# A change to a kernel

A Trainium2 kernel in raw Bass. Each change is traced through the code before it is run; then its result is given, and at the end why.

## The inputs

The reference program's inputs, by name, type and shape:

~~~text
x: float32 [8, 64, 256]
ctx_1024: float32 [8, 1024, 256]
mask_BxS2_bf1: bool [8, 1024]
L0_xattn_cos: float32 [1024, 32]
L0_xattn_sin: float32 [1024, 32]
L0_xattn_ln_lat_g: float32 [256]
L0_xattn_ln_lat_b: float32 [256]
L0_xattn_ln_ctx_g: float32 [256]
L0_xattn_ln_ctx_b: float32 [256]
L0_xattn_Wq: float32 [256, 1024]
L0_xattn_Wkv: float32 [256, 2048]
L0_xattn_Wo: float32 [1024, 256]
L0_xattn_bo: float32 [256]
L0_attn_Wq1: float32 [256, 256]
L0_attn_Wq2: float32 [256, 256]
L0_attn_Wk1: float32 [256, 256]
L0_attn_Wk2: float32 [256, 256]
L0_attn_Wv: float32 [512, 256]
L0_attn_Wc: float32 [256, 512]
L0_attn_gn_w: float32 [32]
L0_attn_gn_b: float32 [32]
L0_attn_gamma: float32 [32]
L0_attn_lq1: float32 [16, 1, 1]
L0_attn_lk1: float32 [16, 1, 1]
L0_attn_lq2: float32 [16, 1, 1]
L0_attn_lk2: float32 [16, 1, 1]
L0_ffn_w1_w: float32 [1024, 256]
L0_ffn_w1_s: float32 [1024]
L0_ffn_w2_w: float32 [1024, 256]
L0_ffn_w2_s: float32 [1024]
L0_ffn_h1_w: float32 [1024, 1024]
L0_ffn_h1_s: float32 [1024]
L0_ffn_h2_w: float32 [1024, 1024]
L0_ffn_h2_s: float32 [1024]
L0_ffn_w3_w: float32 [256, 1024]
L0_ffn_w3_s: float32 [256]
L1_xattn_g_x: float32 [256]
L1_xattn_b_x: float32 [256]
L1_xattn_g_l: float32 [256]
L1_xattn_b_l: float32 [256]
L1_xattn_Wq: float32 [256, 1024]
L1_xattn_Wkv: float32 [256, 2048]
L1_xattn_Wout: float32 [1024, 256]
L1_xattn_g_o: float32 [256]
L1_xattn_b_o: float32 [256]
L1_attn_Wq: float32 [256, 1024]
L1_attn_bq: float32 [1024]
L1_attn_Wkv: float32 [256, 256]
L1_attn_bkv: float32 [256]
L1_attn_Wo: float32 [1024, 256]
L1_ffn_gate_w: float32 [32, 256]
L1_ffn_gate_bias: float32 [32]
L1_ffn_expert_gate: float32 [32, 128, 256]
L1_ffn_expert_up: float32 [32, 128, 256]
L1_ffn_expert_down: float32 [32, 256, 128]
L1_ffn_shared_gate: float32 [256, 256]
L1_ffn_shared_up: float32 [256, 256]
L1_ffn_shared_down: float32 [256, 256]
~~~

## The kernel

This version passes the check below. Parts that the changes do not touch are left out, as marked.

~~~python
from contextlib import ExitStack
import numpy as np
import concourse.bass as bass
from concourse import mybir
F32 = mybir.dt.float32
F32R = mybir.dt.float32r
U8 = mybir.dt.uint8
ALU = mybir.AluOpType
ACT = mybir.ActivationFunctionType
AX = mybir.AxisListType
P = 128
B, N, S, D = 8, 64, 1024, 256
T = B * N
TT = T // P
KD = D // P
KT = S // P
H, DH = 16, 64
PAIRS = H * DH // P
STEPS = 2 * PAIRS
ITERS = B // 2
EPS = 1e-5
MASKED = -1e30
# ... lines 23 to 27 left out
class Chain:
    def __init__(self, engine, sem):
        self.engine, self.sem, self.base, self.n = engine, sem, 0, 0
# ... lines 31 to 40 left out
class Scope:
    def __init__(self, nc, name):
        self.nc, self.name, self.stack, self.sems = nc, name, ExitStack(), []
        self.opened = ExitStack()
# ... lines 45 to 60 left out
    def sb(self, name, shape, dt=F32):
        return self.stack.enter_context(self.nc.sbuf_tensor(f"{self.name}_{name}", shape, dt))
    def ps(self, name, shape, dt=F32):
        return self.stack.enter_context(self.nc.psum_tensor(f"{self.name}_{name}", shape, dt))
    def sem(self, name):
        self.sems.append(self.stack.enter_context(self.nc.semaphore(f"{self.name}_{name}")))
        return self.sems[-1]
# ... lines 68 to 77 left out
        last = v.bn_stats(n.stats[:, t, :], src[:, t, 0:D])
# ... lines 79 to 94 left out
        last = v.tensor_scalar(dst[:, t, 0:D], src[:, t, 0:D], n.mean[:, t:t + 1], n.rstd[:, t:t + 1],
                               ALU.subtract, ALU.mult)
# ... lines 97 to 99 left out
def phase_setup(nc, g, i):
    with Scope(nc, "setup") as sc:
        loaded, zeroed, done = sc.sem("loaded"), sc.sem("zeroed"), sc.sem("done")
# ... lines 103 to 115 left out
def phase_queries(nc, g, i, layer, wq, gain, shift):
    rope = layer == 0
    with Scope(nc, f"q{layer}") as sc:
# ... lines 119 to 122 left out
        zT = sc.sb("zT", [P, KD, T])
        qT, qrT = sc.sb("qT", [P, PAIRS, T]), sc.sb("qrT", [P, PAIRS, T])
        n = norm_tensors(sc, "n", TT)
        tps = sc.ps("tps", [P, KD, T])
        qps = sc.ps("qps", [P, 2, T])
        w_loaded, g_loaded = sc.sem("w_loaded"), sc.sem("g_loaded")
        chain_sem, stored = sc.sem("chain"), sc.sem("stored")
# ... lines 130 to 165 left out
        def _(a):
            norm_root(a, n, 1)
            norm_root(a, n, 2)
            for k in range(KD):
                a.wait_ge(turned, k + 1)
                a.activation(zT[:, k, :], tps[:, k, :], ACT.Copy).then_inc(turned_copied, 1)
# ... lines 172 to 181 left out
        def _(pe):
# ... lines 183 to 190 left out
            for p in range(PAIRS):
                if p >= 2:
                    pe.wait_ge(taken, p - 1)
                    if rope:
                        pe.wait_ge(taken_rot, p - 1)
                for k in range(KD):
# ... lines 197 to 214 stand in the diff
def need(engine, sem, value):
    if not isinstance(value, int) or value > 0:
        engine.wait_ge(sem, value)
def three(pe, out, left, right, start, stop):
    (lh, ll), (rh, rl) = left, right
    pe.matmul(out, lh, rh, start=start, stop=False)
    pe.matmul(out, lh, rl, start=False, stop=False)
    return pe.matmul(out, ll, rh, start=False, stop=stop)
class Context:
# ... lines 224 to 230 stand in the diff
        self.hiT, self.loT = ([sc.sb(f"ctxT_{k}{u}", [P, KD, tiles * P], F32R) for u in range(2)] for k in ("hi", "lo"))
        self.tps = sc.ps("tps", [P, KD, 2 * P])
        if layer == 0:
            self.n = norm_tensors(sc, "n", KT)
        self.loaded, self.tables = sc.sem("ctx_loaded"), sc.sem("tables_loaded")
        self.empty, self.applied, self.affine = sc.sem("empty"), sc.sem("applied"), sc.sem("affine")
        self.turned, self.turned_hi, self.turned_lo = sc.sem("turned"), sc.sem("turned_hi"), sc.sem("turned_lo")
        self.gained = sc.sem("gained")
        self.rows_hi, self.rows_lo = sc.sem("rows_hi"), sc.sem("rows_lo")
# ... lines 240 to 248 stand in the diff
        for u in range(2):
            pool.memset(self.hi[u][:, :, D:D + 2].bitcast(F32), 1.0)
            last = pool.memset(self.lo[u][:, :, D:D + 2].bitcast(F32), 0.0)
# ... lines 252 to 258 stand in the diff
        norm_stats(v, chain, self.n, self.raw, KT)
    def apply(self, v, chain, nth):
        g = self.g
        if self.layer == 0:
            n = self.n
            v.wait_ge(n.std_ready, nth + 1)
            chain(v.reciprocal(n.rstd[:, :], n.std[:, :]))
            v.tensor_copy(g.ctx_mean[:, nth, :], n.mean[:, :])
            v.tensor_copy(g.ctx_rstd[:, nth, :], n.rstd[:, :])
            mean, rstd = n.mean[:, :], n.rstd[:, :]
        else:
# ... lines 270 to 280 stand in the diff
        pool.tensor_tensor(tiles, tiles, self.shift[:, None, :].to_broadcast(wide), ALU.add).then_inc(self.affine, 1)
    def leading_rows(self, a, nth, u):
        a.wait_ge(self.affine, (KT // 2) * (nth + 1))
        a.activation(self.hi[u][:, :, 0:D], self.raw[:, :, :], ACT.Copy).then_inc(self.rows_hi, 1)
    def rest_rows(self, pool, nth, u):
# ... lines 286 to 302 stand in the diff
        a.activation(self.hiT[u][:, :, cols], of, ACT.Copy).then_inc(self.turned_hi, 1)
    def rest_turned(self, v, nth, u, r):
        cols, of = self.turned_cols(r)
        v.wait_ge(self.turned_hi, self.rounds * nth + r + 1)
# ... lines 307 to 326 stand in the diff
        a.activation(pr[:, :, :], pr[:, :, :], ACT.Exp).then_inc(self.exped, 1)
        need(a, self.summed, e - 1)
        a.wait_ge(self.exped, e + 1)
        a.activation(self.ph[j % 2][:, :, :], pr[:, :, :], ACT.Copy).then_inc(self.led, 1)
    def rest(self, engine, pr, it, j):
        engine.wait_ge(self.led, it * STEPS + j + 1)
        engine.tensor_tensor(self.pl[j % 2][:, :, :], pr[:, :, :], self.ph[j % 2][:, :, :].bitcast(F32),
                             ALU.subtract).then_inc(self.rested, 1)
    def sums(self, pe, it, j):
        e, u, ctx = it * STEPS + j, j // PAIRS % 2, self.ctx
        pe.wait_ge(self.rested, e + 1)
        need(pe, self.normed, e)
        if j % PAIRS == 0:
            pe.wait_ge(ctx.rows_lo, it * 2 + j // PAIRS + 1)
        for kt in range(ctx.tiles):
            last = three(pe, self.ups[:, 0:D + 2], (self.ph[j % 2][:, kt, :], self.pl[j % 2][:, kt, :]),
                         (ctx.hi[u][:, kt, :], ctx.lo[u][:, kt, :]), kt == 0, kt == ctx.tiles - 1)
        last.then_inc(self.summed, 1)
    def invert(self, v, it, j):
        e = it * STEPS + j
        v.wait_ge(self.summed, e + 1)
        need(v, self.normed, e - 1)
        v.reciprocal(self.inv[:, j % 2:j % 2 + 1], self.ups[:, D:D + 1]).then_inc(self.inverted, 1)
    def normalise(self, a, it, j):
        e = it * STEPS + j
# ... lines 352 to 384 stand in the diff
        of = of.rearrange("p h (b n) -> p h b n", n=N)
        for half in range(2):
            part = slice(DH * half, DH * half + DH)
            sp.dma_start(to[part, :, half * N:half * N + N], of[part, :, nth, :]).then_inc(loaded, 16)
# ... lines 389 to 396 left out
def phase_cross0(nc, g, i):
    CLIP, LAST = 11.0, 3
    with Scope(nc, "c0") as sc:
        wk_hi, wk_lo = (sc.sb(f"wk_{k}", [P, KD, H * DH], F32R) for k in ("hi", "lo"))
        wv = sc.sb("wv", [P, KD, H * DH])
        cos, sin = sc.sb("cos", [P, S]), sc.sb("sin", [P, S])
        qd = [sc.sb(f"qd{u}", [P, PAIRS, P]) for u in range(2)]
        qrd = [sc.sb(f"qrd{u}", [P, PAIRS, P]) for u in range(2)]
# ... lines 405 to 416 stand in the diff
        block = sc.block()
        @block.sync
        def _(sp):
            def blocks(nth, u):
                load_blocks(sp, ((qd[u], g.q), (qrd[u], g.qr)), blocks_loaded[u], s.scored, nth)
# ... lines 422 to 424 left out
            sp.dma_start(wk, rows(i.l0_wk)).then_inc(s.wk_loaded, 16)
# ... lines 426 to 429 left out
            sp.dma_start(wv[:, :, :], rows(i.l0_wv)).then_inc(s.wv_loaded, 16)
# ... lines 431 to 449 left out
        def _(v):
# ... lines 451 to 456 left out
            def clip(it, j):
                v.wait_ge(s.scored, it * STEPS + j + 1)
                need(v, w.rested, it * STEPS + j)
                v.tensor_scalar(pr[:, :, :], sps[:, :, :], CLIP, -CLIP, ALU.min, ALU.max).then_inc(s.clipped, 1)
            def step(it, j):
                nth, u, p = it * 2 + j // PAIRS + 1, (j // PAIRS + 1) % 2, j % PAIRS
                more = there(it, j + PAIRS)
# ... lines 464 to 475 left out
                if there(it, j - 1):
                    w.invert(v, it, j - 1)
            v.wait_ge(ctx.tables, 32)
            ctx.statistics(v, chain, 0)
            ctx.apply(v, chain, 0)
            v.wait_ge(s.wk_hi, 1)
            v.tensor_tensor(wk_lo[:, :, :], wk, wk_hi[:, :, :].bitcast(F32), ALU.subtract).then_inc(s.wk_lo, 1)
            for r in range(ctx.rounds):
# ... lines 484 to 490 stand in the diff
                nth, u, p = it * 2 + j // PAIRS + 1, (j // PAIRS + 1) % 2, j % PAIRS
                more = there(it, j + PAIRS)
# ... lines 493 to 501 stand in the diff
                    ctx.leading_turned(a, nth, u, p - 2)
                if there(it, j):
                    w.exp(a, pr, s.clipped, it, j)
                if there(it, j - 1):
                    w.normalise(a, it, j - 1)
            norm_root(a, ctx.n, 1)
            a.wait_ge(s.wk_loaded, 16)
            a.activation(wk_hi[:, :, :], wk, ACT.Copy).then_inc(s.wk_hi, 1)
# ... lines 510 to 516 stand in the diff
                e, u, p = it * STEPS + j, j // PAIRS % 2, j % PAIRS
                if p == 0:
                    pe.wait_ge(ctx.turned_lo, (it * 2 + j // PAIRS + 1) * ctx.rounds)
                need(pe, s.roped, e)
                cols = slice(p * P, (p + 1) * P)
                for half in range(2):
                    part = slice(half * 512, half * 512 + 512)
# ... lines 524 to 527 left out
            def scores(it, j):
                e, u, p = it * STEPS + j, j // PAIRS % 2, j % PAIRS
                if p == 0:
                    pe.wait_ge(blocks_loaded[u], (it + j // STEPS + 1) * 64)
                pe.wait_ge(s.roped, e + 1)
                need(pe, s.clipped, e)
                for kt in range(KT):
                    cols = slice(kt * P, kt * P + P)
                    pe.matmul(sps[:, kt, :], kc[j % 2][:, cols], qd[u][:, p, :], start=True, stop=False)
                    last = pe.matmul(sps[:, kt, :], ks[j % 2][:, cols], qrd[u][:, p, :], start=False, stop=True)
                last.then_inc(s.scored, 1)
            def step(it, j):
                nth, p = it * 2 + j // PAIRS + 1, j % PAIRS
                if there(it, j + 1):
                    keys(it, j + 1)
# ... lines 543 to 551 stand in the diff
                    w.sums(pe, it, j - 1)
            for r in range(ctx.rounds):
                ctx.turn(pe, 0, r)
# ... lines 555 to 561 stand in the diff
        ops = sc.ps("ops", [P, TT, 512])
        loaded, biased, out_done = sc.sem("loaded"), sc.sem("biased"), sc.sem("out_done")
        block = sc.block()
        @block.sync
        def _(sp):
            sp.dma_start(wo[:, :, :], rows(i.l0_wo)).then_inc(loaded, 16)
            sp.dma_start(bo[:, :], i.l0_bo).then_inc(loaded, 16)
        @block.vector
        def _(v):
            v.wait_ge(loaded, 32)
            v.tensor_tensor(g.x_tok[:, :, :], g.x_tok[:, :, :], bo[:, None, :].to_broadcast([P, TT, D]),
                            ALU.add).then_inc(biased, 1)
# ... lines 574 to 578 left out
        def _(pe):
            pe.wait_ge(loaded, 32)
# ... lines 581 to 588 left out
    m.tps = [sc.ps(f"{name}_tps{k}", [P, T]) for k in range(KD)]
    m.normed, m.turned, m.copied = (sc.sem(f"{name}_{k}") for k in ("normed", "turned", "copied"))
# ... lines 591 to 605 left out
def phase_attn0(nc, g, i):
    HS, HH = 16, 8
# ... lines 608 to 610 left out
    with Scope(nc, "a0") as sc:
        wqk = sc.sb("wqk", [P, 4, KD, D])
        wv, wc = sc.sb("wv", [P, KD, 2 * D]), sc.sb("wc", [P, C4, D])
# ... lines 614 to 627 left out
        sps = [sc.ps(f"sps{u}", [P, 2, HH, N]) for u in range(2)]
# ... lines 629 to 661 left out
        def _(v):
# ... lines 663 to 671 left out
            for b in range(B):
                v.wait_ge(s.projected, 8 + b + 1)
                src = pps[b % 2].rearrange("p (h c e) -> p h c e", c=2, e=32)
                for c in range(2):
                    part = slice(N * c, N * c + N)
# ... lines 677 to 710 left out
            wide = [P, C4 * B, N]
# ... lines 712 to 818 left out
def phase_ffn0(nc, g, i):
    F = 1024
    M = F // P
    with Scope(nc, "f0") as sc:
# ... lines 823 to 876 left out
        def _(pe):
# ... lines 878 to 889 left out
            for layer, (w, src, loaded, ready) in enumerate(((h1, ha, s.h1_loaded, s.hidden), (h2, hb, s.h2_loaded, s.gelued))):
                pe.wait_ge(loaded, 16)
# ... lines 892 to 902 left out
            for t in range(TT):
# ... lines 904 to 908 left out
                    last = pe.matmul(up[t % 2][:, 0:D], ha[:, k, t * P:(t + 1) * P], w3[:, k, :],
                                     start=(k == 0), stop=(k == M - 1))
# ... lines 911 to 941 stand in the diff
            sp.dma_start(ctx.shift[:, :], i.l1_ctx_b).then_inc(ctx.tables, 16)
            sp.dma_start(mask8[:, :, :], i.mask).then_inc(ctx.tables, 16)
            sp.wait_ge(s.zeroed, 1)
            blocks(0, 0)
            sp.dma_start(wk[:, :, :], rows(i.l1_wkT)).then_inc(s.w_loaded, 16)
            sp.dma_start(wv[:, :, :], rows(i.l1_wv)).then_inc(s.w_loaded, 16)
            load_batches(sp, ctx, blocks)
        @block.gpsimd
        def _(pool):
            ctx.constants(pool)
# ... lines 952 to 1112 stand in the diff
        res, resn = sc.sb("res", [P, TT, D]), sc.sb("resn", [P, TT, D])
        n = norm_tensors(sc, "n", TT)
        ops = sc.ps("ops", [P, TT, 512])
        loaded, chain_sem, out_done = sc.sem("loaded"), sc.sem("chain"), sc.sem("out_done")
        block = sc.block()
        @block.sync
        def _(sp):
            sp.dma_start(wo[:, :, :], rows(i.l1_wo)).then_inc(loaded, 16)
            sp.dma_start(og[:, :], i.l1_out_g).then_inc(loaded, 16)
            sp.dma_start(ob[:, :], i.l1_out_b).then_inc(loaded, 16)
        @block.vector
        def _(v):
# ... lines 1125 to 1131 left out
            wide = [P, TT, D]
            v.wait_ge(loaded, 48)
# ... lines 1134 to 1147 left out
def phase_attn1(nc, g, i):
    HN, HD = 8, P
    UNITS = TT
    HP = HN // 2
    with Scope(nc, "a1") as sc:
# ... lines 1153 to 1164 left out
        sps = [sc.ps(f"sps{u}", [P, 2, HP, N]) for u in range(2)]
# ... lines 1166 to 1178 left out
        def _(v):
# ... lines 1180 to 1204 left out
            def normalise(unit):
                v.wait_ge(s.exped, unit + 1)
                of = sm[unit % 2]
                chain(v.tensor_reduce(su[:, :, :], of[:, :, :, :], AX.X, ALU.add))
                chain(v.reciprocal(rs[:, :, :], su[:, :, :]))
                v.tensor_tensor(of[:, :, :, :], of[:, :, :, :], rs[:, :, :, None].to_broadcast([P, 2, HP, N]),
                                ALU.mult).then_inc(s.probs, 1)
# ... lines 1212 to 1220 left out
        def _(a):
            turned_norm_scalar(a, m)
            def exp(unit):
                a.wait_ge(s.shifted, unit + 1)
                a.activation(sm[unit % 2][:, :, :, :], sm[unit % 2][:, :, :, :], ACT.Exp).then_inc(s.exped, 1)
# ... lines 1226 to 1239 left out
        def _(pe):
# ... lines 1241 to 1260 left out
            def scores(unit):
                if unit >= 2:
                    pe.wait_ge(s.shifted, unit - 1)
                for b in range(2):
                    for h in range(HP):
                        q = qT[:, 2 * unit + b, 2 * h:2 * h + 2, :].rearrange("p h n -> p (h n)")
                        last = pe.matmul(sps[unit % 2][:, b, h, :], q, kT[:, 2 * unit + b, :], start=True, stop=True)
                last.then_inc(s.scored, 1)
# ... lines 1269 to 1296 left out
def phase_experts(nc, g, i):
    E, GROUPS, PER, TOP_GROUPS = EXPERTS, 4, EXPERTS // 4, 2
    ALL = E + 2
    RING = 4
    with Scope(nc, "e1") as sc:
# ... lines 1302 to 1304 left out
        score, choice, masked, left = (sc.sb(k, [P, TT, E]) for k in ("score", "choice", "masked", "left"))
        best = sc.sb("best", [P, TT, GROUPS, 8])
        gsum, rank, gmask = (sc.sb(k, [P, TT, GROUPS]) for k in ("gsum", "rank", "gmask"))
        more, same = sc.sb("more", [P, TT, GROUPS, GROUPS]), sc.sb("same", [P, TT, GROUPS, GROUPS])
# ... lines 1309 to 1317 left out
        loaded = [sc.sem(f"loaded{u}") for u in range(RING)]
# ... lines 1319 to 1337 left out
        def _(v):
# ... lines 1339 to 1349 left out
            wide = [P, TT, GROUPS, GROUPS]
# ... lines 1351 to 1381 left out
            def add(e, u):
# ... lines 1383 to 1459 left out
def build(nc, i, o, only=range(6)):
    with Scope(nc, "g") as sc:
# ... lines 1462 to 1466 left out
        g.lat = nc.dram_tensor("lat", (B, N, D), F32, kind="Internal").ap()
# ... lines 1468 to 1470 left out
                g.zT = sx.sb("zT", [P, PAIRS, T])
# ... lines 1472 to 1480 left out
                g.zT = sx.sb("zT", [P, PAIRS, T])
# ... lines 1482 to 1488 left out
def laid_out(a):
    wide = lambda v: np.ascontiguousarray(np.broadcast_to(v, (P, v.shape[-1])))
# ... lines 1491 to 1551 left out
~~~

## The check

Each version is built for the chip and then run in the instruction-level simulator with its race detector on. The run must end, and the outputs must be finite and agree with the reference within bounds. A version can fail by a data race, a semaphore race, a deadlock, NaN or inf, wrong values, a read of memory that it has not written, or a refusal by the build. The simulator fills memory that was never written with NaN and refuses most reads of bytes that still belong to an earlier tile. The race detector takes semaphore waits and drains, with what follows from them, as order. Queue order serves between TensorE's matmuls and transposes, except in the row-tile case below; on another engine it does not order a compute instruction's write after an earlier compute instruction's read, whatever the distance. It also counts as data races, when nothing orders them, two engines on one PSUM bank and 32-partition quadrant, reads included; two matmuls from different row tiles of one tiling mode into one bank and quadrant; and two Pool instructions in which different Q7 cores both read or both write the same 16 partitions, the cores being counted from each operand's start partition. A wait on an engine's compute instruction covers its earlier compute instructions. Most reads of SBUF or PSUM bytes last written under another tensor's name are refused, padding included.

## Change 1, to the kernel above

~~~diff
--- before.py
+++ after.py
@@ -197,18 +197,18 @@
                     last = pe.matmul(qps[:, p % 2, :], w[:, k, p * P:(p + 1) * P], zT[:, k, :],
                                      start=(k == 0), stop=(k == KD - 1))
                 last.then_inc(projected, 1)
-def pipelined(engine, step, lead, chain=None, per_iteration=0):
+def pipelined(engine, step, lead, steps, chain=None, per_iteration=0):
     for j in range(lead):
         step(0, j)
     before = chain.n if chain else 0
     with engine.Fori(0, ITERS - 1) as it:
         if chain:
             chain.enter(it, per_iteration)
-        for j in range(lead, lead + STEPS):
+        for j in range(lead, lead + steps):
             step(it, j)
         if chain:
             chain.leave(before, per_iteration, ITERS - 1)
-    for j in range(lead, lead + STEPS):
+    for j in range(lead, lead + steps):
         step(ITERS - 1, j)
 def there(it, j):
     return not isinstance(it, int) or 0 <= STEPS * it + j < B * PAIRS
@@ -224,7 +224,8 @@
     def __init__(self, g, i, layer, sc):
         self.g, self.i, self.layer = g, i, layer
         self.tiles = tiles = KT + layer
-        self.rounds = -(-tiles // 2)
+        self.first = layer
+        self.rounds = KT // 2 + layer
         self.raw = sc.sb("raw", [P, tiles, D])
         self.gain, self.shift = sc.sb("gain", [P, D]), sc.sb("shift", [P, D])
         self.hi, self.lo = ([sc.sb(f"ctx_{k}{u}", [P, tiles, D + 2], F32R) for u in range(2)] for k in ("hi", "lo"))
@@ -240,9 +241,9 @@
     def load(self, sp, nth):
         need(sp, self.turned, self.rounds * nth)
         need(sp, self.rows_lo, nth)
-        sp.dma_start(self.raw[:, 0:KT, :], self.i.ctx[nth].rearrange("(p k) d -> p k d", k=KT)).then_inc(self.loaded, 16)
+        sp.dma_start(self.raw[:, self.first:, :], self.i.ctx[nth].rearrange("(p k) d -> p k d", k=KT)).then_inc(self.loaded, 16)
         if self.layer:
-            sp.dma_start(self.raw[0:N, KT, :], self.g.lat[nth]).then_inc(self.loaded, 16)
+            sp.dma_start(self.raw[0:N, 0, :], self.g.lat[nth]).then_inc(self.loaded, 16)
     def wait_loaded(self, engine, nth):
         engine.wait_ge(self.loaded, 16 * (1 + self.layer) * (nth + 1))
     def constants(self, pool):
@@ -252,7 +253,7 @@
         last.then_inc(self.empty, 1)
         pool.wait_ge(self.empty, 1)
         if self.layer:
-            pool.memset(self.raw[N:P, KT, :], 0.0).then_inc(self.empty, 1)
+            pool.memset(self.raw[N:P, 0, :], 0.0).then_inc(self.empty, 1)
             pool.wait_ge(self.empty, 2)
     def statistics(self, v, chain, nth):
         self.wait_loaded(v, nth)
@@ -270,11 +271,12 @@
             self.wait_loaded(v, nth)
             mean, rstd = g.ctx_mean[:, nth, :], g.ctx_rstd[:, nth, :]
         for t in range(KT):
-            last = v.tensor_scalar(self.raw[:, t, :], self.raw[:, t, :], mean[:, t:t + 1], rstd[:, t:t + 1],
+            tile = self.raw[:, self.first + t, :]
+            last = v.tensor_scalar(tile, tile, mean[:, t:t + 1], rstd[:, t:t + 1],
                                    ALU.subtract, ALU.mult)
         last.then_inc(self.applied, 1)
     def shifts(self, pool, nth, r):
-        wide, tiles = [P, 2, D], self.raw[:, 2 * r:2 * r + 2, :]
+        wide, tiles = [P, 2, D], self.raw[:, self.first + 2 * r:self.first + 2 * r + 2, :]
         pool.wait_ge(self.applied, nth + 1)
         pool.tensor_tensor(tiles, tiles, self.gain[:, None, :].to_broadcast(wide), ALU.mult).then_inc(self.gained, 1)
         pool.wait_ge(self.gained, (KT // 2) * nth + r + 1)
@@ -286,17 +288,23 @@
         pool.wait_ge(self.rows_hi, nth + 1)
         pool.tensor_tensor(self.lo[u][:, :, 0:D], self.raw[:, :, :], self.hi[u][:, :, 0:D].bitcast(F32),
                            ALU.subtract).then_inc(self.rows_lo, 1)
+    def turned_tiles(self, r):
+        start = self.first + 2 * (r - self.first)
+        return range(max(start, 0), start + 2)
     def turn(self, pe, nth, r):
-        pe.wait_ge(self.affine, (KT // 2) * nth + min(r + 1, KT // 2))
+        if r < self.first:
+            pe.wait_ge(self.applied, nth + 1)
+        else:
+            pe.wait_ge(self.affine, (KT // 2) * nth + r - self.first + 1)
         need(pe, self.turned_lo, self.rounds * nth + r)
         for k in range(KD):
-            for c in range(min(2, self.tiles - 2 * r)):
-                last = pe.transpose(self.tps[:, k, c * P:c * P + P], self.raw[:, 2 * r + c, k * P:(k + 1) * P],
+            for c, t in enumerate(self.turned_tiles(r)):
+                last = pe.transpose(self.tps[:, k, c * P:c * P + P], self.raw[:, t, k * P:(k + 1) * P],
                                     self.g.ident[:, :])
         last.then_inc(self.turned, 1)
     def turned_cols(self, r):
-        width = P * min(2, self.tiles - 2 * r)
-        return slice(2 * r * P, 2 * r * P + width), self.tps[:, :, 0:width]
+        tiles = self.turned_tiles(r)
+        return slice(tiles[0] * P, (tiles[-1] + 1) * P), self.tps[:, :, 0:len(tiles) * P]
     def leading_turned(self, a, nth, u, r):
         cols, of = self.turned_cols(r)
         a.wait_ge(self.turned, self.rounds * nth + r + 1)
@@ -307,20 +315,18 @@
         v.tensor_tensor(self.loT[u][:, :, cols], of, self.hiT[u][:, :, cols].bitcast(F32),
                         ALU.subtract).then_inc(self.turned_lo, 1)
 class Weighted:
-    def __init__(self, g, sc, ctx, wv, zT, zps):
-        self.g, self.ctx, self.wv, self.zT, self.zps = g, ctx, wv, zT, zps
+    def __init__(self, g, sc, ctx, wv, uT, uTps, zps):
+        self.g, self.ctx, self.wv, self.uT, self.uTps, self.zps = g, ctx, wv, uT, uTps, zps
+        self.zT = g.zT
         tiles = ctx.tiles
         self.ph, self.pl = ([sc.sb(f"p{k}{u}", [P, tiles, P], F32R) for u in range(2)] for k in "hl")
         self.inv = sc.sb("inv", [P, 2])
         self.un = [sc.sb(f"un{u}", [P, D]) for u in range(2)]
-        self.uT = [sc.sb(f"uT{u}", [P, KD, P]) for u in range(2)]
         self.ups = sc.ps("ups", [P, 512])
-        self.uTps = sc.ps("uTb", [P, 512])[:, 0:KD * P].rearrange("p (k q) -> p k q", k=KD)
-        for_sem = lambda k: sc.sem(k)
-        self.exped, self.led, self.rested = for_sem("exped"), for_sem("led"), for_sem("rested")
-        self.summed, self.inverted, self.normed = for_sem("summed"), for_sem("inverted"), for_sem("normed")
-        self.sumsT, self.sumsT_copied = for_sem("sumsT"), for_sem("sumsT_copied")
-        self.valued, self.valued_copied = for_sem("valued"), for_sem("valued_copied")
+        self.exped, self.led, self.rested = sc.sem("exped"), sc.sem("led"), sc.sem("rested")
+        self.summed, self.inverted, self.normed = sc.sem("summed"), sc.sem("inverted"), sc.sem("normed")
+        self.sumsT, self.sumsT_copied = sc.sem("sumsT"), sc.sem("sumsT_copied")
+        self.valued, self.valued_copied = sc.sem("valued"), sc.sem("valued_copied")
     def exp(self, a, pr, ready, it, j):
         e = it * STEPS + j
         a.wait_ge(ready, e + 1)
@@ -352,33 +358,37 @@
         a.wait_ge(self.inverted, e + 1)
         need(a, self.sumsT, e - 1)
         a.activation(self.un[j % 2][:, :], self.ups[:, 0:D], ACT.Copy, scale=self.inv[:, j % 2:j % 2 + 1]).then_inc(self.normed, 1)
-    def turn_sums(self, pe, it, j):
-        e = it * STEPS + j
-        pe.wait_ge(self.normed, e + 1)
+    def turn_sums(self, pe, it, first, count):
+        e = it * STEPS + first
+        pe.wait_ge(self.normed, e + count)
         need(pe, self.sumsT_copied, e)
-        for k in range(KD):
-            last = pe.transpose(self.uTps[:, k, :], self.un[j % 2][:, k * P:(k + 1) * P], self.g.ident[:, :])
-        last.then_inc(self.sumsT, 1)
-    def copy_sumsT(self, a, it, j):
-        e = it * STEPS + j
-        a.wait_ge(self.sumsT, e + 1)
-        need(a, self.valued, e - 1)
-        a.activation(self.uT[j % 2][:, :, :], self.uTps, ACT.Copy).then_inc(self.sumsT_copied, 1)
-    def values(self, pe, it, j):
-        e, p = it * STEPS + j, j % PAIRS
-        pe.wait_ge(self.sumsT_copied, e + 1)
+        for c in range(count):
+            for k in range(KD):
+                last = pe.transpose(self.uTps[:, c, k, :], self.un[(first + c) % 2][:, k * P:(k + 1) * P], self.g.ident[:, :])
+        last.then_inc(self.sumsT, count)
+    def copy_sumsT(self, a, it, first, count):
+        e = it * STEPS + first
+        a.wait_ge(self.sumsT, e + count)
+        need(a, self.valued, e - count * (len(self.uT) - 1))
+        a.activation(self.uT[first // count % len(self.uT)][:, :, :, :], self.uTps, ACT.Copy).then_inc(self.sumsT_copied, count)
+    def values(self, pe, it, first, count):
+        e = it * STEPS + first
+        pe.wait_ge(self.sumsT_copied, e + count)
         need(pe, self.valued_copied, e)
-        for k in range(KD):
-            last = pe.matmul(self.zps, self.wv[:, k, p * P:(p + 1) * P], self.uT[j % 2][:, k, :],
-                             start=(k == 0), stop=(k == KD - 1))
-        last.then_inc(self.valued, 1)
-    def copy_values(self, a, it, j):
-        zTb = self.zT[:, :, :].rearrange("p h (b n) -> p h b n", n=N)
-        a.wait_ge(self.valued, it * STEPS + j + 1)
+        for c in range(count):
+            p = (first + c) % PAIRS
+            for k in range(KD):
+                last = pe.matmul(self.zps[:, c, :], self.wv[:, k, p * P:(p + 1) * P],
+                                 self.uT[first // count % len(self.uT)][:, c, k, :], start=(k == 0), stop=(k == KD - 1))
+        last.then_inc(self.valued, count)
+    def copy_values(self, a, it, first, count):
+        zTb, p = self.zT[:, :, :].rearrange("p h (b n) -> p h b n", n=N), first % PAIRS
+        a.wait_ge(self.valued, it * STEPS + first + count)
         for half in range(2):
             part = slice(DH * half, DH * half + DH)
-            last = a.activation(zTb[part, j % PAIRS, it * 2 + j // PAIRS, :], self.zps[part, half * N:half * N + N], ACT.Copy)
-        last.then_inc(self.valued_copied, 1)
+            last = a.activation(zTb[part, p:p + count, it * 2 + first // PAIRS, :],
+                                self.zps[part, :, half * N:half * N + N], ACT.Copy)
+        last.then_inc(self.valued_copied, count)
 def load_blocks(sp, pairs, loaded, scored, nth):
     need(sp, scored, PAIRS * (nth - 1))
     for to, of in pairs:
@@ -405,12 +415,14 @@
         kc = [sc.sb(f"kc{u}", [P, S]) for u in range(2)]
         ks = [sc.sb(f"ks{u}", [P, S]) for u in range(2)]
         pr = sc.sb("pr", [P, KT, P])
-        zT, wk = g.zT, g.zT[:, 0:4, :].rearrange("p (k a) t -> p k (a t)", k=KD)
+        wk = g.zT[:, 0:4, :].rearrange("p (k a) t -> p k (a t)", k=KD)
         ctx = Context(g, i, 0, sc)
         kps = sc.ps("kps", [P, S])
         sps = sc.ps("sps", [P, KT, P])
-        zb = sc.ps("zb", [P, 512])
-        w = Weighted(g, sc, ctx, wv, zT, zb[:, 0:P])
+        uTb, zb = sc.ps("uTb", [P, 512]), sc.ps("zb", [P, 512])
+        uT = [sc.sb(f"uT{u}", [P, 1, KD, P]) for u in range(2)]
+        w = Weighted(g, sc, ctx, wv, uT, uTb[:, 0:KD * P].rearrange("p (c k q) -> p c k q", c=1, k=KD),
+                     zb[:, 0:P].rearrange("p (c q) -> p c q", c=1))
         s = Names(**{name: sc.sem(name) for name in (
             "wk_loaded wk_hi wk_lo wv_loaded rope_loaded chain zeroed keys roped scored clipped").split()})
         blocks_loaded = [sc.sem(f"blocks_loaded{u}") for u in range(2)]
@@ -484,7 +496,7 @@
                 ctx.rest_turned(v, 0, 0, r)
             v.wait_ge(s.rope_loaded, 32)
             rope(0, 0)
-            pipelined(v, step, LAST, chain, 2 * 4)
+            pipelined(v, step, LAST, STEPS, chain, 2 * 4)
         @block.scalar
         def _(a):
             def step(it, j):
@@ -493,9 +505,9 @@
                 if p == 0 and more:
                     norm_root(a, ctx.n, nth + 1)
                 if there(it, j - 3):
-                    w.copy_values(a, it, j - 3)
+                    w.copy_values(a, it, j - 3, 1)
                 if there(it, j - 2):
-                    w.copy_sumsT(a, it, j - 2)
+                    w.copy_sumsT(a, it, j - 2, 1)
                 if p == 4 and more:
                     ctx.leading_rows(a, nth, u)
                 if 2 <= p <= 5 and more:
@@ -510,7 +522,7 @@
             for r in range(ctx.rounds):
                 ctx.leading_turned(a, 0, 0, r)
             ctx.leading_rows(a, 0, 0)
-            pipelined(a, step, LAST)
+            pipelined(a, step, LAST, STEPS)
         @block.tensor
         def _(pe):
             def keys(it, j):
@@ -543,9 +555,9 @@
                 if there(it, j):
                     scores(it, j)
                 if there(it, j - 3):
-                    w.values(pe, it, j - 3)
+                    w.values(pe, it, j - 3, 1)
                 if there(it, j - 2):
-                    w.turn_sums(pe, it, j - 2)
+                    w.turn_sums(pe, it, j - 2, 1)
                 if 2 <= p <= 5 and there(it, j + PAIRS):
                     ctx.turn(pe, nth, p - 2)
                 if there(it, j - 1):
@@ -555,7 +567,7 @@
             pe.wait_ge(s.wk_lo, 1)
             pe.wait_ge(s.wv_loaded, 16)
             keys(0, 0)
-            pipelined(pe, step, LAST)
+            pipelined(pe, step, LAST, STEPS)
 def phase_out0(nc, g, i):
     with Scope(nc, "o0") as sc:
         wo, bo = sc.sb("wo", [P, PAIRS, D]), sc.sb("bo", [P, D])
@@ -911,31 +923,39 @@
                 last.then_inc(s.out_done, 1)
 def phase_cross1(nc, g, i):
     K9 = KT + 1
-    LAST = 4
+    QQ = 2 * P
+    CHUNKS = (K9 + 1) // 2
+    BANKS = 3
+    PER_BATCH = PAIRS // 2
+    PER_ITER = 2 * PER_BATCH
+    LAST = 2
     with Scope(nc, "c1") as sc:
         wk, wv = sc.sb("wk", [P, PAIRS, D]), sc.sb("wv", [P, KD, H * DH])
         mask8, maskb = sc.sb("mask8", [P, B, KT], U8), sc.sb("maskb", [P, B, K9])
         qd = [sc.sb(f"qd{u}", [P, PAIRS, P]) for u in range(2)]
-        qh, ql = ([sc.sb(f"q{k}{u}", [P, KD, P], F32R) for u in range(2)] for k in "hl")
-        pr = [sc.sb(f"pr{u}", [P, K9, P]) for u in range(2)]
-        top = [sc.sb(f"top{u}", [P, P]) for u in range(2)]
-        peak = sc.sb("peak", [P, 1])
-        peaks = [sc.sb(f"peaks{u}", [P, P]) for u in range(2)]
+        qh, ql = ([sc.sb(f"q{k}{u}", [P, KD, QQ], F32R) for u in range(2)] for k in "hl")
+        pr = [sc.sb(f"pr{u}", [P, K9, QQ]) for u in range(2)]
+        top, peak, peaks = sc.sb("top", [P, QQ]), sc.sb("peak", [P, 2]), sc.sb("peaks", [P, 2, P])
         ctx = Context(g, i, 1, sc)
-        sps = sc.ps("sps", [P, 12, P])
-        qb, mb = (sc.ps(k, [P, 512]) for k in ("qb", "mb"))
-        qaps = qb[:, 0:KD * P].rearrange("p (k q) -> p k q", k=KD)
-        topT, peakb = mb[:, 0:P], mb[:, P:2 * P]
-        w = Weighted(g, sc, ctx, wv, g.zT, qb[:, KD * P:KD * P + P])
+        sps = sc.ps("sps", [P, BANKS, 2, QQ])
+        qb, mb, uTb = (sc.ps(k, [P, 512]) for k in ("qb", "mb", "uTb"))
+        qaps = qb[:, :].rearrange("p (k q) -> p k q", k=KD)
+        topT, peakb = mb[:, 0:QQ].rearrange("p (c q) -> p c q", c=2), mb[:, QQ:2 * QQ].rearrange("p (c q) -> p c q", c=2)
+        w = Weighted(g, sc, ctx, wv, [sc.sb("uT", [P, 2, KD, P])],
+                     uTb[:, :].rearrange("p (c k q) -> p c k q", c=2, k=KD), topT)
         s = Names(**{name: sc.sem(name) for name in (
             "w_loaded chain zeroed absorbed absorbed_hi absorbed_lo scored masked topped topT peaked "
             "spread shifted").split()})
         blocks_loaded = [sc.sem(f"blocks_loaded{u}") for u in range(2)]
         block = sc.block()
+        def when(j):
+            return j // PER_BATCH + 1, (j // PER_BATCH + 1) % 2, j % PER_BATCH
+        def part(j, c):
+            return pr[j % 2][:, :, c * P:(c + 1) * P]
         @block.sync
         def _(sp):
             def blocks(nth, u):
-                load_blocks(sp, ((qd[u], g.q),), blocks_loaded[u], s.scored, nth)
+                load_blocks(sp, ((qd[u], g.q),), blocks_loaded[u], s.absorbed, nth)
             sp.wait_ge(ctx.empty, 2)
             ctx.load(sp, 0)
             sp.dma_start(ctx.gain[:, :], i.l1_ctx_g).then_inc(ctx.tables, 16)
@@ -952,161 +972,187 @@
             pool.memset(qd[0][:, :, :], 0.0)
             pool.memset(qd[1][:, :, :], 0.0).then_inc(s.zeroed, 1)
             def step(it, j):
-                nth, u, p = it * 2 + j // PAIRS + 1, (j // PAIRS + 1) % 2, j % PAIRS
-                more = there(it, j + PAIRS)
-                if p < KT // 2 and more:
-                    ctx.shifts(pool, nth, p)
-                if there(it, j - 1):
-                    w.rest(pool, pr[(j - 1) % 2], it, j - 1)
-                if p == 5 and more:
-                    ctx.rest_rows(pool, nth, u)
+                nth, u, q = when(j)
+                more = there(it, 2 * j + PAIRS)
+                for c in range(2):
+                    if there(it, 2 * j - 2):
+                        w.rest(pool, part(j - 1, c), it, 2 * j - 2 + c)
+                    if 1 <= q <= 2 and more:
+                        ctx.shifts(pool, it * 2 + nth, 2 * (q - 1) + c)
+                if q == 3 and more:
+                    ctx.rest_rows(pool, it * 2 + nth, u)
             pool.wait_ge(ctx.tables, 48)
             for r in range(KT // 2):
                 ctx.shifts(pool, 0, r)
             ctx.rest_rows(pool, 0, 0)
-            pipelined(pool, step, LAST)
+            pipelined(pool, step, LAST, PER_ITER)
         @block.vector
         def _(v):
             chain = Chain(v, s.chain)
             def rest_absorbed(it, j):
-                v.wait_ge(s.absorbed_hi, it * STEPS + j + 1)
+                v.wait_ge(s.absorbed_hi, it * PER_ITER + j + 1)
                 v.tensor_tensor(ql[j % 2][:, :, :], qaps, qh[j % 2][:, :, :].bitcast(F32),
                                 ALU.subtract).then_inc(s.absorbed_lo, 1)
             def masked(it, j):
-                e = it * STEPS + j
-                v.wait_ge(s.scored, e + 1)
-                need(v, w.rested, e - 1)
-                v.tensor_tensor(pr[j % 2][:, :, :], sps[:, 0:K9, :],
-                                maskb[:, it * 2 + j // PAIRS, :, None].to_broadcast([P, K9, P]),
-                                ALU.add).then_inc(s.masked, 1)
+                e = it * PER_ITER + j
+                need(v, w.rested, (e - 1) * 2)
+                for c in range(CHUNKS):
+                    tiles = slice(2 * c, min(2 * c + 2, K9))
+                    count = tiles.stop - tiles.start
+                    v.wait_ge(s.scored, e * CHUNKS + c + 1)
+                    v.tensor_tensor(pr[j % 2][:, tiles, :], sps[:, c % BANKS, 0:count, :],
+                                    maskb[:, it * 2 + j // PER_BATCH, tiles, None].to_broadcast([P, count, QQ]),
+                                    ALU.add).then_inc(s.masked, 1)
             def top_of(it, j):
-                e = it * STEPS + j
-                v.wait_ge(s.masked, e + 1)
-                need(v, s.topT, e - 1)
-                v.tensor_reduce(top[j % 2][:, :], pr[j % 2][:, :, :].rearrange("p k q -> p q k"), AX.X,
+                e = it * PER_ITER + j
+                v.wait_ge(s.masked, (e + 1) * CHUNKS)
+                need(v, s.topT, e)
+                v.tensor_reduce(top[:, :], pr[j % 2][:, :, :].rearrange("p k q -> p q k"), AX.X,
                                 ALU.max).then_inc(s.topped, 1)
             def peak_of(it, j):
-                e = it * STEPS + j
+                e = it * PER_ITER + j
                 v.wait_ge(s.topT, e + 1)
                 chain(v.tensor_reduce(peak[:, :], topT, AX.X, ALU.max))
-                need(v, s.spread, e - 1)
-                v.tensor_scalar(peaks[j % 2][:, :], g.ident[:, :], peak[:, 0:1], None, ALU.mult).then_inc(s.peaked, 1)
+                need(v, s.spread, e)
+                v.tensor_tensor(peaks[:, :, :], g.ident[:, None, :].to_broadcast([P, 2, P]),
+                                peak[:, :, None].to_broadcast([P, 2, P]), ALU.mult).then_inc(s.peaked, 1)
             def shift_by_peak(it, j):
-                v.wait_ge(s.spread, it * STEPS + j + 1)
-                v.tensor_tensor(pr[j % 2][:, :, :], pr[j % 2][:, :, :], peakb[:, None, :].to_broadcast([P, K9, P]),
-                                ALU.subtract).then_inc(s.shifted, 1)
+                v.wait_ge(s.spread, it * PER_ITER + j + 1)
+                for c in range(2):
+                    v.tensor_tensor(part(j, c), part(j, c), peakb[:, None, c, :].to_broadcast([P, K9, P]),
+                                    ALU.subtract).then_inc(s.shifted, 1)
             def step(it, j):
-                nth, u, p = it * 2 + j // PAIRS + 1, (j // PAIRS + 1) % 2, j % PAIRS
-                more = there(it, j + PAIRS)
-                if there(it, j + 1):
+                nth, u, q = when(j)
+                more = there(it, 2 * j + PAIRS)
+                if there(it, 2 * j + 2):
                     rest_absorbed(it, j + 1)
-                if 3 <= p and more:
-                    ctx.rest_turned(v, nth, u, p - 3)
-                if p == 0 and more:
-                    ctx.apply(v, chain, nth)
-                if there(it, j - 1):
-                    shift_by_peak(it, j - 1)
-                if there(it, j):
+                if there(it, 2 * j):
                     masked(it, j)
                     top_of(it, j)
-                if there(it, j - 2):
-                    w.invert(v, it, j - 2)
-                if there(it, j):
+                if there(it, 2 * j - 2):
+                    w.invert(v, it, 2 * j - 2)
+                if there(it, 2 * j):
                     peak_of(it, j)
-            v.memset(maskb[0:N, :, KT], 0.0)
-            v.memset(maskb[N:P, :, KT], MASKED)
+                if 1 <= q and more:
+                    ctx.rest_turned(v, it * 2 + nth, u, (0, 1, 3)[q - 1])
+                if there(it, 2 * j - 2):
+                    w.invert(v, it, 2 * j - 1)
+                if there(it, 2 * j):
+                    shift_by_peak(it, j)
+                if 2 <= q and more:
+                    ctx.rest_turned(v, it * 2 + nth, u, 2 * (q - 1))
+                if q == 0 and more:
+                    ctx.apply(v, chain, it * 2 + nth)
+            v.memset(maskb[0:N, :, 0], 0.0)
+            v.memset(maskb[N:P, :, 0], MASKED)
             v.wait_ge(ctx.tables, 48)
-            chain(v.tensor_scalar(maskb[:, :, 0:KT], mask8[:, :, :], -1.0, -MASKED, ALU.add, ALU.mult))
+            chain(v.tensor_scalar(maskb[:, :, 1:K9], mask8[:, :, :], -1.0, -MASKED, ALU.add, ALU.mult))
             ctx.apply(v, chain, 0)
             for r in range(ctx.rounds):
                 ctx.rest_turned(v, 0, 0, r)
             rest_absorbed(0, 0)
-            pipelined(v, step, LAST, chain, STEPS)
+            pipelined(v, step, LAST, PER_ITER, chain, PER_ITER)
         @block.scalar
         def _(a):
             def lead_absorbed(it, j):
-                e = it * STEPS + j
+                e = it * PER_ITER + j
                 a.wait_ge(s.absorbed, e + 1)
-                need(a, s.scored, e - 1)
+                need(a, s.scored, (e - 1) * CHUNKS)
                 a.activation(qh[j % 2][:, :, :], qaps, ACT.Copy).then_inc(s.absorbed_hi, 1)
             def step(it, j):
-                nth, u, p = it * 2 + j // PAIRS + 1, (j // PAIRS + 1) % 2, j % PAIRS
-                more = there(it, j + PAIRS)
-                if there(it, j + 1):
+                nth, u, q = when(j)
+                more = there(it, 2 * j + PAIRS)
+                if there(it, 2 * j + 2):
                     lead_absorbed(it, j + 1)
-                if 3 <= p and more:
-                    ctx.leading_turned(a, nth, u, p - 3)
-                if there(it, j - 3):
-                    w.normalise(a, it, j - 3)
-                if there(it, j - 4):
-                    w.copy_values(a, it, j - 4)
-                if there(it, j - 3):
-                    w.copy_sumsT(a, it, j - 3)
-                if there(it, j - 1):
-                    w.exp(a, pr[(j - 1) % 2], s.shifted, it, j - 1)
-                if p == 4 and more:
-                    ctx.leading_rows(a, nth, u)
+                if there(it, 2 * j - 4):
+                    w.copy_sumsT(a, it, 2 * j - 4, 2)
+                if there(it, 2 * j - 2):
+                    for c in range(2):
+                        w.exp(a, part(j - 1, c), s.shifted, it, 2 * j - 2 + c)
+                if there(it, 2 * j - 4):
+                    w.copy_values(a, it, 2 * j - 4, 2)
+                if there(it, 2 * j - 2):
+                    w.normalise(a, it, 2 * j - 2)
+                if 1 <= q and more:
+                    ctx.leading_turned(a, it * 2 + nth, u, (0, 1, 3)[q - 1])
+                if there(it, 2 * j - 2):
+                    w.normalise(a, it, 2 * j - 1)
+                if 2 <= q and more:
+                    ctx.leading_turned(a, it * 2 + nth, u, 2 * (q - 1))
+                if q == 3 and more:
+                    ctx.leading_rows(a, it * 2 + nth, u)
             for r in range(ctx.rounds):
                 ctx.leading_turned(a, 0, 0, r)
             lead_absorbed(0, 0)
             ctx.leading_rows(a, 0, 0)
-            pipelined(a, step, LAST)
+            pipelined(a, step, LAST, PER_ITER)
         @block.tensor
         def _(pe):
             def absorb(it, j):
-                e, u, p = it * STEPS + j, j // PAIRS % 2, j % PAIRS
-                if p == 0:
-                    pe.wait_ge(blocks_loaded[u], (it + j // STEPS + 1) * 32)
-                need(pe, w.valued_copied, e - LAST - 1)
+                e, u = it * PER_ITER + j, j // PER_BATCH % 2
+                if j % PER_BATCH == 0:
+                    pe.wait_ge(blocks_loaded[u], (it + j // PER_ITER + 1) * 32)
                 need(pe, s.absorbed_lo, e)
-                for k in range(KD):
-                    last = pe.matmul(qaps[:, k, :], wk[:, p, k * P:(k + 1) * P], qd[u][:, p, :], start=True, stop=True)
+                for c in range(2):
+                    p = (2 * j + c) % PAIRS
+                    for k in range(KD):
+                        last = pe.matmul(qaps[:, k, c * P:(c + 1) * P], wk[:, p, k * P:(k + 1) * P], qd[u][:, p, :],
+                                         start=True, stop=True)
                 last.then_inc(s.absorbed, 1)
             def scores(it, j):
-                e, u, p = it * STEPS + j, j // PAIRS % 2, j % PAIRS
-                if p == 0:
-                    pe.wait_ge(ctx.turned_lo, (it * 2 + j // PAIRS + 1) * ctx.rounds)
+                e, u = it * PER_ITER + j, j // PER_BATCH % 2
+                if j % PER_BATCH == 0:
+                    pe.wait_ge(ctx.turned_lo, (it * 2 + j // PER_BATCH + 1) * ctx.rounds)
                 pe.wait_ge(s.absorbed_lo, e + 1)
-                need(pe, s.masked, e)
-                for kt in range(K9):
-                    cols = slice(kt * P, (kt + 1) * P)
-                    for k in range(KD):
-                        last = three(pe, sps[:, kt, :], (ctx.hiT[u][:, k, cols], ctx.loT[u][:, k, cols]),
-                                     (qh[j % 2][:, k, :], ql[j % 2][:, k, :]), k == 0, k == KD - 1)
-                last.then_inc(s.scored, 1)
+                for c in range(CHUNKS):
+                    need(pe, s.masked, e * CHUNKS + (c - BANKS if c >= BANKS else (0, 1, -1 - CHUNKS + BANKS)[c] - 1) + 1)
+                    for t in range(2 * c, min(2 * c + 2, K9)):
+                        cols = slice(t * P, (t + 1) * P)
+                        for k in range(KD):
+                            last = three(pe, sps[:, c % BANKS, t % 2, :], (ctx.hiT[u][:, k, cols], ctx.loT[u][:, k, cols]),
+                                         (qh[j % 2][:, k, :], ql[j % 2][:, k, :]), k == 0, k == KD - 1)
+                    last.then_inc(s.scored, 1)
             def turn_top(it, j):
-                e = it * STEPS + j
+                e = it * PER_ITER + j
                 pe.wait_ge(s.topped, e + 1)
-                need(pe, s.shifted, e)
-                pe.transpose(topT, top[j % 2][:, :], g.ident[:, :]).then_inc(s.topT, 1)
+                need(pe, s.shifted, 2 * e)
+                need(pe, w.valued_copied, 2 * (e - 1))
+                for c in range(2):
+                    last = pe.transpose(topT[:, c, :], top[:, c * P:(c + 1) * P], g.ident[:, :])
+                last.then_inc(s.topT, 1)
             def spread(it, j):
-                pe.wait_ge(s.peaked, it * STEPS + j + 1)
-                pe.matmul(peakb, g.ones[:, :], peaks[j % 2][:, :], start=True, stop=True).then_inc(s.spread, 1)
+                pe.wait_ge(s.peaked, it * PER_ITER + j + 1)
+                pe.matmul(peakb, g.ones[:, :], peaks[:, :, :], start=True, stop=True).then_inc(s.spread, 1)
             def step(it, j):
-                nth, p = it * 2 + j // PAIRS + 1, j % PAIRS
-                if there(it, j + 1):
+                nth, u, q = when(j)
+                more = there(it, 2 * j + PAIRS)
+                if there(it, 2 * j + 2):
                     absorb(it, j + 1)
-                if there(it, j):
+                if there(it, 2 * j - 4):
+                    w.turn_sums(pe, it, 2 * j - 4, 2)
+                if there(it, 2 * j):
                     scores(it, j)
-                if there(it, j - 1):
-                    spread(it, j - 1)
-                if there(it, j - 4):
-                    if there(it, j + 1):
-                        pe.wait_ge(s.absorbed_lo, it * STEPS + j + 2)
-                    w.values(pe, it, j - 4)
-                if there(it, j - 3):
-                    w.turn_sums(pe, it, j - 3)
-                if there(it, j - 2):
-                    w.sums(pe, it, j - 2)
-                if 2 <= p <= 6 and there(it, j + PAIRS):
-                    ctx.turn(pe, nth, p - 2)
-                if there(it, j):
+                if there(it, 2 * j - 4):
+                    if there(it, 2 * j - 2):
+                        pe.wait_ge(s.shifted, 2 * (it * PER_ITER + j))
+                    w.values(pe, it, 2 * j - 4, 2)
+                if there(it, 2 * j - 2):
+                    w.sums(pe, it, 2 * j - 2)
+                if there(it, 2 * j):
                     turn_top(it, j)
+                if 1 <= q and more:
+                    ctx.turn(pe, it * 2 + nth, (0, 1, 3)[q - 1])
+                if there(it, 2 * j - 2):
+                    w.sums(pe, it, 2 * j - 1)
+                if there(it, 2 * j):
+                    spread(it, j)
+                if 2 <= q and more:
+                    ctx.turn(pe, it * 2 + nth, 2 * (q - 1))
             for r in range(ctx.rounds):
                 ctx.turn(pe, 0, r)
             pe.wait_ge(s.w_loaded, 32)
             absorb(0, 0)
-            pipelined(pe, step, LAST)
+            pipelined(pe, step, LAST, PER_ITER)
 def phase_out1(nc, g, i):
     with Scope(nc, "o1") as sc:
         wo, og, ob = sc.sb("wo", [P, PAIRS, D]), sc.sb("og", [P, D]), sc.sb("ob", [P, D])
~~~

### Trace

1. The hunks in order.
- `pipelined` takes `steps`.
- `Context`: `first = layer`, `rounds = KT // 2 + layer`. The latent tile of `raw` moves from index KT to 0 (load, memset, apply, shifts). `turned_tiles`, `turn` and `turned_cols` are rewritten.
- `Weighted`: `uT`, `uTps` and `zps` are passed in. `turn_sums`, `copy_sumsT`, `values` and `copy_values` work on `count` pairs and increment by `count`.
- `phase_cross0`: count 1, `uTb` allocated outside.
- `phase_cross1`: two pairs per step. `QQ`=256, `CHUNKS`=5, `BANKS`=3, `PER_BATCH`=4, `PER_ITER`=8, `LAST`=2. `sps` becomes three banks of [2, 256]; `mb` holds `topT`, `peakb` and `zps`. `load_blocks` receives `s.absorbed` instead of `s.scored`. The steps of all engines are reordered.

2. Loop trips. `step(0,0)` and `step(0,1)` come first, then `it` 0..2 with j 2..9, then `it`=3 with j 2..9: 34 steps, e = 0..33. `there(it, 2*j)` means 16·it+2j < 64, so 32 work steps. At it=3, j=8, `2*j-2` gives 62 and `2*j-4` gives 60; at j=9 only `2*j-4`=62 is present. `more` at it=3 holds for j=2,3, batch 7. The counts close.

3. Context indices. Layer 1: r=0 gives range(0,1), r=1 gives 1,2, r=4 gives 7,8; rounds is 5. Layer 0: r gives 2r, 2r+1 with 4 rounds, as before. Who writes tile 0? `memset(self.raw[N:P, 0, :])` fills the upper half and the latent DMA rows 0:N; `sp.wait_ge(ctx.empty, 2)` orders the memset first. `turn` at r=0 waits `applied`, which follows `wait_loaded`. `maskb` is masked at index 0 to match. Order of rounds: q=1 gives 0, q=2 gives 1 and 2, q=3 gives 3 and 4. Closed.

4. Space. PSUM in c1: `sps` 3 banks, `qb`, `mb`, `uTb`, `tps`, `ups`, one each: 8. In c0: `kps` 2, `sps` 2, `tps`, `uTb`, `zb`, `ups`: 8. SBUF: `qh`/`ql` add 4096 bytes and `pr` 9216; c1's own tensors come to about 161,400 bytes and `zT` adds 16,384. The remaining globals are partly left out, but some 30 KiB stay under the 208 KiB usable. No suspicion remains there.

5. Can `scores` overwrite a bank still being read? The waits on `masked` are: c=0, 5e; c=1, 5e+1; c=2, 5e−3; c=3, 5e+1; c=4, 5e+2. Chunk 2 alone would need 5e−2 (bank 2, chunk 2 of the previous step), but c=0 has already waited for 5e. Chunk 1's 5e+1 wants this step's chunk 0 masked; its `scored` increment has been issued before, so `masked` can run. At e=0 this is 1, which is met. Closed.

6. Bank `mb`, with three engines. `values` at step e waits `s.shifted` ≥ 2e, which covers the Vector reads of `topT` and `peakb` of e−1. `turn_top` waits `valued_copied` ≥ 2(e−1), which is exactly the pair `2*j-4`, `2*j-3`. `spread` waits `peaked`, issued after `peak_of` read `topT`. `shift_by_peak` waits `spread`. At e=33 the `shifted` wait is skipped, but e=32 already waited for 64. The bank × quadrant rule of the Trainium skill's PSUM page is kept.

7. `Weighted` with count 2. The single `uT` is protected by `need(a, self.valued, e - 0)`. `normalise` for odd e=2j−1 needs `sumsT` ≥ 2j−2, which the pair 2j−4, 2j−3 gives. `pr[j % 2]` is rewritten after `rested` ≥ 2(e−1), that is through step e−2. `copy_values` writes [64, 2, 64] from [64, 2, 64]. An increment by 2 on a compute instruction is new: the overview of the Trainium skill lists compute semaphores as incrementing by 1, without saying that a larger one is refused. This stays a small doubt.

8. Engine order within a middle step. PE: absorb(j+1), turn_sums, scores, values, sums(2j−2), turn_top, turn, sums(2j−1), spread, turn. ACT has `copy_sumsT` and both `exp` before `copy_values`, then normalise(2j−2), so `turn_top` and sums(2j−1) get their counts. DVE runs invert(2j−2) before `peak_of`, and `rest_turned` before invert(2j−1), matching PE. No cycle among these three engines.

9. The moved wait in `load_blocks`. Its line is `need(sp, scored, PAIRS * (nth - 1))`, unchanged, with PAIRS = 16·64/128 = 8. The caller now passes `s.absorbed`. How often does that semaphore rise? `absorb` ends with `last.then_inc(s.absorbed, 1)` once per step, a step covering two pairs: 4 per batch, 32 in all. In c0 `s.scored` still rises 8 per batch. In the old c1 `scored` also rose 8 per batch.

10. The loads by number. `nth` is the batch, as `of[part, :, nth, :]` shows. The qd buffer of batch nth is free once batch nth−2 has been absorbed, at 4(nth−1).
- nth=1: waits 0, skipped.
- nth=2: waits 8; needs batches 0 and 1 absorbed, both loaded. It passes, late.
- nth=3: waits 16; needs e=0..15, that is batches 0 to 3.
- nth=7: waits 48, above the total of 32.

For batch 3, `absorb` at e=12 (it=1, j=4, u=1) has `pe.wait_ge(blocks_loaded[u], (it + j // PER_ITER + 1) * 32)` = 64. `blocks_loaded[1]` gets 32 from batch 1 and 32 from batch 3. So e=12 waits for batch 3's blocks, while SP waits for `absorbed` = 16, and `absorbed` stops at 12.

11. Could another path release it? `load_batches` is left out, but `blocks` always goes through `load_blocks`, so every order of its calls meets the nth=3 wait before issuing those DMAs. `absorbed` has one incrementing line. PE is in order, so it stops at absorb for e=12, issued in step e=11. The other engines then starve: ACT waits on `absorbed` ≥ 13, DVE on `absorbed_hi`. The phase never ends.

12. Could a race come before? The reuse of qd is over-protected, not under-protected. The `qb` reuse is held by `absorbed_lo`; `ql` is rewritten after `absorbed_hi`, which ACT issues only after `scored` ≥ 5(e−1). `top` is held by `topT` ≥ e, `peaks` by `spread` ≥ e, and `peak` through the `peaked` to `topT` path on PE. None found.

13. Weighing: the circle between SP's wait for 16 and PE's wait for `blocks_loaded[1]` ≥ 64 is certain on every schedule. The only rival is a build refusal over the increment of 2, which no printed rule forces. The forecast is a hang in the cross-attention of layer 1, with batch 3's query blocks never loaded.

Verdict before the run: it deadlocks (chance of passing: 3 in 100).

### Result

The version deadlocked.

~~~text
DeadlockException: Deadlock detected!
simulate(): machine quiescent with 7 timeline(s) still parked — deadlock:
  Core 0: SP waits for PE, PE waits for SP.
  The program has branches, so an instruction said to be still to come may never run.
  Core 0: SP is stuck at I-11325 (FusedRegOps, just before kernel.py:398): c1_absorbed (Sem239) is 12 and must be >= 16. PE I-7814 (Matmult, kernel.py:1099) adds 1 on each pass of its loop, and PE is stuck in that loop at I-8011; 12 more instructions would add to it.
  Core 0: PE is stuck at I-8011 (RegisterAlu, just before kernel.py:1099): c1_blocks_loaded1 (Sem250) is 32 and must be >= 64. SP I-5676 (DMACopy, kernel.py:398) would add 16, but comes 1 instruction after I-11325, where SP is stuck; 1 more instruction would add to it.
  Core 0: PL is stuck at I-5764 (TensorTensor, kernel.py:339): c1_led (Sem227) is 20 and must be >= 21. ACT I-6969 (Activation, kernel.py:336) adds 1 on each pass of its loop, and ACT is stuck in that loop at I-11379; 29 more instructions would add to it.
  Core 0: ACT is stuck at I-11379 (FusedRegOps, just before kernel.py:1061): c1_absorbed (Sem239) is 12 and must be >= 13. PE I-7814 (Matmult, kernel.py:1099) adds 1 on each pass of its loop, and PE is stuck in that loop at I-8011; 12 more instructions would add to it.
  Core 0: DVE is stuck at I-6110 (TensorTensor, kernel.py:994): c1_absorbed_hi (Sem240) is 12 and must be >= 13. ACT I-6953 (Activation, kernel.py:1061) adds 1 on each pass of its loop, and ACT is stuck in that loop at I-11379; 12 more instructions would add to it.
~~~

## Trying a fix

Steps 9 to 11 found it: SP's wait for c1_absorbed at 16 is PAIRS * (nth - 1) for batch 3, PE's 64 is that batch's blocks_loaded1, and 12 ends batch 2. The multiplier must be PER_BATCH in phase_cross1 only, since phase_cross0 still counts eight.

~~~diff
--- before.py
+++ after.py
@@ -390,6 +390,6 @@
                                 self.zps[part, :, half * N:half * N + N], ACT.Copy)
         last.then_inc(self.valued_copied, count)
-def load_blocks(sp, pairs, loaded, scored, nth):
-    need(sp, scored, PAIRS * (nth - 1))
+def load_blocks(sp, pairs, loaded, consumed, nth, per_batch=PAIRS):
+    need(sp, consumed, per_batch * (nth - 1))
     for to, of in pairs:
         of = of.rearrange("p h (b n) -> p h b n", n=N)
@@ -956,5 +956,5 @@
         def _(sp):
             def blocks(nth, u):
-                load_blocks(sp, ((qd[u], g.q),), blocks_loaded[u], s.absorbed, nth)
+                load_blocks(sp, ((qd[u], g.q),), blocks_loaded[u], s.absorbed, nth, PER_BATCH)
             sp.wait_ge(ctx.empty, 2)
             ctx.load(sp, 0)
~~~

Batch 3 now waits for 8 and batch 7 for 24. Each count is the end of batch nth - 2, whose absorb matmuls were the last readers of qd[u], so the reuse stays ordered and the circle opens. phase_cross0 keeps its factor of 8. The remaining risk is a race or a wrong value that the deadlock hid in the new two-pair schedule; its waits on mb, sps and pr recount cleanly. Chance of passing: 90 in 100.

The patched version passed the check.

The run confirms that all eight batches' query blocks load and that the check finds no race or wrong value behind the deadlock; the patched version was not run on a chip. The patch cures the fault. It adds no order beyond the last use of `qd[u]` and gives up neither an overlap nor a part of the change. Both callers of `load_blocks` now match their semaphores, so the printed code shows no other place to mend.

## Why change 1 failed

The deciding rule comes from the code: a wait's threshold and the increments it counts must share a unit. Before the change both callers passed `s.scored`, raised once per pair, so the factor `PAIRS` in `load_blocks` was right for each. The Trainium skill's page on debugging hangs names unsatisfiable semaphore waits as a cause of hangs, so a chip would hang too (not run).

The trace in hindsight. The deciding steps 9 to 11 hold, and the verdict followed from them.

The recount agrees elsewhere: 34 steps, 32 absorbs, the `masked` waits 5e, 5e+1, 5e−3, 5e+1, 5e+2, and eight PSUM banks.

Step 4 left the remaining globals unsummed, and step 11 reasoned around the unprinted `load_batches`. The failing run already settled step 7's doubt, since increments of 2 build and count. It stopped PE at the absorb for e=12, so step 12's finding of no race was untested beyond that; the patched version ran to the end and bears it out in the simulator.

To carry over. When a change makes one pipeline step cover two units, or hands a shared helper another semaphore, recount that semaphore's increments per batch against every threshold waited for on it. A threshold that is too high can deadlock, and one that is too low can let a buffer be overwritten while it is still read.
